# A change to a kernel

A Trainium2 kernel in raw Bass. Each change is traced through the code before it is run; then its result is given, and at the end why.

## The inputs

From the reference program:

~~~python
kernel_name = 'mk_seq_postln_d1_jaxref_r8_8ce2a7'
~~~

The reference program's inputs, by name, type and shape:

~~~text
L0_attn_x: float32 [8, 256, 256]
L0_attn_Wq1: float32 [256, 256]
L0_attn_Wq2: float32 [256, 256]
L0_attn_Wk: float32 [256, 256]
L0_attn_Wv: float32 [256, 256]
L0_attn_Wlam: float32 [256, 16]
L0_attn_Wo: float32 [256, 256]
L0_ffn_router_weight: float32 [8, 256]
L0_ffn_sh_gate: float32 [1024, 256]
L0_ffn_sh_up: float32 [1024, 256]
L0_ffn_sh_down: float32 [256, 1024]
L0_ffn_r_gate: float32 [128, 256]
L0_ffn_r_up: float32 [128, 256]
L0_ffn_r_down: float32 [256, 128]
~~~

## The kernel

This version passes the check below. Parts that the changes do not touch are left out, as marked.

~~~python
from contextlib import ExitStack
import concourse.bass as bass
from concourse import mybir
P = 128
B, T, D = 8, 256, 256
HEADS = 16
HEAD_DIM = D // HEADS
QHEADS = 2 * HEADS
INTER, MOE_INTER, ROUTED = 1024, 128, 8
TT = T // P
DK = D // P
FF_UNITS = (INTER + MOE_INTER) // P
SHARED_UNITS = INTER // P
QK_BLOCKS = 3 * D // P
Q_BLOCKS = 2 * D // P
QK_JOBS = QK_BLOCKS // 2
Q_JOBS = Q_BLOCKS // 2
BLOCK_HEADS = P // HEAD_DIM
PROJ_COLS = 4 * D + HEADS
Q_PARTS = (0, 0, 0, 1, 1, 2)
K_PARTS = (0, 1, 2, 0, 1, 0)
SLOTS = len(Q_PARTS)
STACK_LOADS = 2 * SLOTS
STACK_ROWS = SLOTS * HEAD_DIM
# ... lines 25 to 30 stand in the diff
SCALE_STEPS = 4
SCALE_GROUP, SCALE_UNIT = 3, 2
LAST_STEPS = 3
V_COLS = 32
RING = 3
STACKS = 2
X_SLOTS = 3
REST_SLOTS = 2
HALF = P // 2
Q_TILES = T // HALF
KEY_BLOCKS = D // P
# ... lines 42 to 50 stand in the diff
FF_SCORES = {0: 4, 2: 5, 4: 6}
PROJ_CHUNKS = QK_JOBS + 1
SEAM_UNITS = 2
W_PROJ = PROJ_CHUNKS
W_OUT = W_PROJ + 1
W_ROUTER = W_OUT + 1
SCALE = float(HEAD_DIM) ** -0.5
NEG = -3.0e38
EPS = 1e-5
F32 = mybir.dt.float32
F32R = mybir.dt.float32r
BF16 = mybir.dt.bfloat16
# ... lines 63 to 68 stand in the diff
            return ctx.enter_context(nc.sbuf_tensor(name, shape, dt))
        def sem(name):
            return ctx.enter_context(nc.semaphore(name))
        scratch = nc.dram_tensor("qk_parts_dram", [3, HEAD_DIM, BLOCK_HEADS, QK_JOBS, 2 * T], BF16, kind="Internal").ap()
        wp_hi, wp_lo = sb("wp_hi", [P, DK, PROJ_COLS], F32R), sb("wp_lo", [P, DK, PROJ_COLS], F32R)
        wo_hi, wo_lo = sb("wo_hi", [P, DK, D], F32R), sb("wo_lo", [P, DK, D], F32R)
        wg_hi, wg_lo = sb("wg_hi", [P, DK, 2 * FF_UNITS * P], F32R), sb("wg_lo", [P, DK, 2 * FF_UNITS * P], F32R)
        wd_hi, wd_lo = sb("wd_hi", [P, FF_UNITS, D], F32R), sb("wd_lo", [P, FF_UNITS, D], F32R)
        wr_hi, wr_lo = sb("wr_hi", [P, DK, P], F32R), sb("wr_lo", [P, DK, P], F32R)
        ident = sb("ident", [P, P])
        ident_b = sb("ident_b", [P, P], BF16)
        mask_b = sb("mask_b", [P, HALF], BF16)
# ... lines 81 to 84 left out
        q_stacks = [sb(f"q_stack{k}", [P, BLOCK_HEADS, Q_JOBS, 2 * T], BF16) for k in range(STACKS)]
        k_stacks = [sb(f"k_stack{k}", [P, BLOCK_HEADS, KEY_BLOCKS, T], BF16) for k in range(STACKS)]
# ... lines 87 to 89 left out
        neg_max = sb("neg_max", [P, HEADS, Q_TILES])
# ... lines 91 to 95 left out
        y2 = sb("y2", [P, D])
        yT_hi, yT_lo = sb("yT_hi", [P, DK, T], F32R), sb("yT_lo", [P, DK, T], F32R)
        xz = [sb(f"xz{k}", [P, TT, D]) for k in range(X_SLOTS)]
        x1T_hi, x1T_lo = sb("x1T_hi", [P, DK, T], F32R), sb("x1T_lo", [P, DK, T], F32R)
        ln_stats = sb("ln_stats", [P, 2, TT, 6])
        ln_mv = sb("ln_mv", [P, 2, TT, 2])
# ... lines 102 to 107 stand in the diff
        logitT = sb("logitT", [ROUTED, T])
        top8 = sb("top8", [P, TT, 8])
        comb = sb("comb", [P, 6, TT])
        mlp_out = sb("mlp_out", [P, 2 * TT, D])
# ... lines 112 to 114 left out
        wo_raw, wr_raw = xz[1][:, :, :], xz[2][:, :, 0:P]
        gu_cols = 2 * FF_UNITS * P
        yv_cols = GROUPS * T
        GU_PIECES = ((1, slice(0, gu_cols), prob_flat[:, DK * PROJ_COLS:DK * PROJ_COLS + gu_cols]),
                     (0, slice(0, yv_cols), yv[:, :, :].rearrange("p g t -> p (g t)")),
                     (0, slice(yv_cols, gu_cols), mlp_out[:, RING, 0:gu_cols - yv_cols]))
        DOWN_PIECES = ((slice(0, RING), mlp_out[:, 0:RING, :]), (slice(RING, 2 * RING), gate_t[:, :, :]),
# ... lines 122 to 127 stand in the diff
        ybank = [ctx.enter_context(nc.psum_tensor(f"ybank{k}", [P, 512], F32)) for k in range(2)]
# ... lines 129 to 134 stand in the diff
        wg_loaded = [sem(f"wg{n}_loaded") for n in range(len(GU_PIECES))]
        wd_loaded = [sem(f"wd{n}_loaded") for n in range(len(DOWN_PIECES))]
        parts_stored = [sem(f"parts{p}_stored") for p in range(3)]
        stack_loaded, max_loaded, out_stored = sem("stack_loaded"), sem("max_loaded"), sem("out_stored")
        consts_made, const_step = sem("consts_made"), sem("const_step")
        w_hi_done, w_lo_done = sem("w_hi_done"), sem("w_lo_done")
        mlp_w_hi_done, mlp_w_lo_done = sem("mlp_w_hi_done"), sem("mlp_w_lo_done")
# ... lines 142 to 147 stand in the diff
        y1_full, y2_full, y1_done, y2_done, y_done = (sem(n) for n in ("y1_full", "y2_full", "y1_done", "y2_done", "y_done"))
        yT_full, yT_hi_done, yT_lo_done, wo_full, z1_done = (sem(n) for n in ("yT_full", "yT_hi_done", "yT_lo_done", "wo_full", "z1_done"))
        x1_done, x1T_full, x1T_hi_done, x1T_lo_done = (sem(n) for n in ("x1_done", "x1T_full", "x1T_hi_done", "x1T_lo_done"))
        attn_step = sem("attn_step")
        norm1_scale, norm2_scale = sem("norm1_scale"), sem("norm2_scale")
        last_scale = sem("last_scale")
        gu_full, gate_th_done, gate_done, h_done, h_hi_done, h_lo_done = (sem(n) for n in ("gu_full", "gate_th_done", "gate_done", "h_done", "h_hi_done", "h_lo_done"))
        logitT_full, logitT_done, logit_full, top_done, top_exp_done = (sem(n) for n in ("logitT_full", "logitT_done", "logit_full", "top_done", "top_exp_done"))
        shared_full, routed_full, z2_shared_done, z2_done, out_done = (sem(n) for n in ("shared_full", "routed_full", "z2_shared_done", "z2_done", "out_done"))
        shared_copied, routed_copied = sem("shared_copied"), sem("routed_copied")
        last_shared_full, last_routed_full, last_shared_added, last_norm_step = (sem(n) for n in ("last_shared_full", "last_routed_full", "last_shared_added", "last_norm_step"))
        router_step, norm2_step = sem("router_step"), sem("norm2_step")
        ATTN_STEPS = 1 + 3 * TT + NORM1_STEPS
        def is_first(b):
            return b == 0
        def rest_slot(b, n):
            return rest[:, (b * QK_JOBS + n) % REST_SLOTS, :]
        def s_job(u):
# ... lines 166 to 171 stand in the diff
            return ap.rearrange("p (h i t) -> p h i t", h=2, i=Q_TILES)
        def part_order(p, n):
            view = "p (i h t) -> p h i t" if n < Q_JOBS else "p (h i t) -> p h i t"
            return parts[:, p, n, :].rearrange(view, h=2, i=Q_TILES)
        def qk_bank(b, n):
            return (ybank[0], ybank[1], misc if is_first(b) else ybank[0])[n]
        block = ctx.enter_context(nc.Block())
        @block.sync
        def _(sp):
            def load_xt(b):
                if not is_first(b):
                    sp.wait_ge(xt_hi_done, b)
                    sp.wait_ge(xt_lo_done, b)
                sp.dma_start(xt_raw[:, :, :], xT[b].rearrange("(k p) t -> p k t", p=P)).then_inc(xt_loaded, 16)
# ... lines 186 to 188 left out
            def store_parts(b, jobs):
                for n in jobs:
                    for p in range(3):
                        store_part(b, n, p)
            def load_stacks(b):
                if b >= STACKS:
                    sp.wait_ge(t_full, (b - STACKS + 1) * T_UNITS)
                for p in range(3):
                    sp.wait_ge(parts_stored[p], (b + 1) * (16 * QK_JOBS))
                    for s in range(SLOTS):
                        rows = slice(s, STACK_ROWS, SLOTS)
# ... lines 200 to 203 left out
            def load_max(b):
                for p, made in enumerate((max_h_done, max_l_done)):
                    sp.wait_ge(made, b + 1)
                    sp.dma_start(q_stacks[b % STACKS][STACK_ROWS + p:STACK_ROWS + p + 1, :, :, :], max_parts[:, p, :]).then_inc(max_loaded, 16)
            def load_x(b):
                if b >= X_SLOTS:
                    sp.wait_ge(out_stored, (b - X_SLOTS + 1) * 16)
                elif b > 0:
                    sp.wait_ge(w_lo_done, W_ROUTER)
                sp.dma_start(xz[b % X_SLOTS][:, :, :], x[b].rearrange("(t p) d -> p t d", p=P)).then_inc(x_loaded, 16)
# ... lines 214 to 219 stand in the diff
                    store_parts(i + 1, range(QK_JOBS))
                if i + 2 < B:
                    load_xt(i + 2)
                load_max(i)
                if has_next:
                    load_stacks(i + 1)
                if is_first(i):
                    for n, (units, raw) in enumerate(DOWN_PIECES):
                        sp.dma_start(raw, w_down.rearrange("(n p) d -> p n d", p=P)[:, units, :]).then_inc(wd_loaded[n], 16)
                if has_last:
                    store_out(i - 2)
            load_xt(0)
            for c in range(PROJ_CHUNKS):
                cols = proj_chunk(c)
                sp.dma_start(wp_raw[:, :, cols], w_proj[:, cols].rearrange("(k p) n -> p k n", p=P)).then_inc(wp_loaded[c], 16)
# ... lines 235 to 246 stand in the diff
            for t in range(TT):
                sp.wait_ge(out_done, (B - 1) * TT + t + 1)
                sp.dma_start(out[B - 1, t * P:(t + 1) * P, :], xz[(B - 1) % X_SLOTS][:, t, :]).then_inc(out_stored, 16)
# ... lines 250 to 269 stand in the diff
                pool.affine_select(out=half, in_=half, compare_op=ALU.is_ge, fill=NEG, base=0,
# ... lines 271 to 276 stand in the diff
            def rest_part(b, n):
                pool.wait_ge(qk_raw_done, (b - 1) * QK_JOBS + n + 1)
                pool.wait_ge(qk_h_done, b * QK_JOBS + n + 1)
                raw = psum_order(rest_slot(b, n))
                pool.tensor_tensor(raw, raw, part_order(0, n), ALU.subtract).then_inc(qk_rest_done, 1)
            def first_scale(b):
                base = b * SCALE_STEPS
# ... lines 284 to 292 left out
            def second_scale(b):
# ... lines 294 to 296 left out
                pool.tensor_scalar(ln_t[:, 1, 0, :], ln_mv[:, 1, :, 1], 1.0, EPS, ALU.mult, ALU.add).then_inc(norm2_scale, 1)
                pool.wait_ge(norm2_scale, 2 * b + 1)
                pool.tensor_tensor(ln_t[:, 1, 1, :], ln_t[:, 1, 0, :], minus_half[:, :], ALU.pow).then_inc(norm2_scale, 1)
            def third_part(b, n):
                if not is_first(b):
# ... lines 302 to 310 stand in the diff
                    pool.tensor_tensor(h_lo[:, n, :], h_full[:, n % RING, :], h_hi[:, n, :].bitcast(F32),
                                       ALU.subtract).then_inc(h_lo_done, 1)
            def causal(b, groups):
                for g in groups:
                    first = prob[:, g % RING, 0:2, 0:T].rearrange("p x (i c) -> p x i c", i=2)
                    last = prob[:, g % RING, 2, :].rearrange("p (x i c) -> p x i c", x=2, i=2)
                    for units, v in ((2, first), (3, last)):
                        pool.wait_ge(exp_done, b * T_UNITS + 3 * g + units)
                        pool.affine_select(out=v, in_=v, compare_op=ALU.is_ge, fill=0.0, base=0,
                                           pattern=[[0, 2], [HALF, 2], [0, 2], [1, HALF]], channel_multiplier=-1).then_inc(causal_done, 1)
# ... lines 321 to 329 left out
            def iteration(i, has_next, has_prev, has_last):
# ... lines 331 to 353 left out
                if has_prev:
                    h_rests(i - 1, range(FF_Y0, FF_UNITS))
                if is_first(i):
                    for n, (units, raw) in enumerate(DOWN_PIECES):
# ... lines 358 to 363 stand in the diff
            h_rests(B - 1, range(SCALE_UNIT))
            second_scale(B - 2)
            h_rests(B - 1, range(SCALE_UNIT, FF_UNITS))
            for t in range(TT):
                one = slice(t, t + 1)
# ... lines 369 to 371 left out
                pool.tensor_scalar(ln_t[:, 1, 0, one], ln_mv[:, 1, t, 1:2], 1.0, EPS, ALU.mult, ALU.add).then_inc(last_scale, 1)
                pool.wait_ge(last_scale, 2 * t + 1)
                pool.tensor_tensor(ln_t[:, 1, 1, one], ln_t[:, 1, 0, one], minus_half[:, one], ALU.pow).then_inc(last_scale, 1)
        @block.scalar
        def _(act):
            def copy(o, i):
                return nc.scalar.activation(o, i, ACT.Copy)
# ... lines 379 to 384 stand in the diff
                copy(rest_slot(b, n), qk_bank(b, n)[:, :]).then_inc(qk_raw_done, 1)
            def first_part(b, n):
                act.wait_ge(qk_full, b * QK_JOBS + n + 1)
                if not is_first(b):
                    act.wait_ge(parts_stored[0], b * (16 * QK_JOBS))
                copy(part_order(0, n), psum_order(qk_bank(b, n)[:, :])).then_inc(qk_h_done, 1)
            def second_part(b, n):
                act.wait_ge(qk_rest_done, b * QK_JOBS + n + 1)
                if not is_first(b):
                    act.wait_ge(parts_stored[1], b * (16 * QK_JOBS))
                copy(part_order(1, n), psum_order(rest_slot(b, n))).then_inc(qk_m_done, 1)
# ... lines 396 to 399 left out
            def max_first(b):
                act.wait_ge(maxT_full, b + 1)
                if not is_first(b):
                    act.wait_ge(max_loaded, b * (16 * MAX_PARTS))
                copy(max_parts[:, 0, :], misc[0:HEADS * Q_TILES, 0:P]).then_inc(max_h_done, 1)
            def exps(b, g, units=range(3)):
                for u in units:
                    act.wait_ge(t_full, b * T_UNITS + 3 * g + u + 1)
                    if u == 0 and g >= RING:
                        act.wait_ge(pv_full, b * GROUPS + g - RING + 1)
                    act.activation(prob[:, g % RING, u, :], ring[u][:, :], ACT.Exp, scale=SCALE).then_inc(exp_done, 1)
# ... lines 411 to 417 stand in the diff
            def h_first(b, n):
                act.wait_ge(h_done, b * FF_UNITS + n + 1)
                copy(h_hi[:, n, :], h_full[:, n % RING, :]).then_inc(h_hi_done, 1)
# ... lines 421 to 428 left out
            def first_norm(b):
                act.wait_ge(norm1_scale, (b + 1) * SCALE_STEPS)
                z = xz[b % X_SLOTS]
                for t in range(TT):
                    act.activation(z[:, t, :], z[:, t, :], ACT.Identity, bias=ln_shift[:, t:t + 1],
                                   scale=ln_t[:, 0, 1, t:t + 1]).then_inc(x1_done, 1)
# ... lines 435 to 456 left out
            def iteration(i, has_next, has_prev, has_last):
# ... lines 458 to 480 left out
                if has_prev:
                    router_exp(i - 1)
                    mlp_units(i - 1, (FF_FIRST,))
                max_first(i)
# ... lines 485 to 491 stand in the diff
                    gate_tanh(i - 1, FF_SCORES[0])
                for g in range(1, GROUPS):
                    exps(i, g)
                    if has_prev and g in FF_SCORES:
# ... lines 496 to 510 left out
                if has_next:
                    values(i + 1, 1)
            def split_weight(hi, raw, loaded, done=w_hi_done):
                act.wait_ge(loaded, 16)
                copy(hi, raw).then_inc(done, 1)
# ... lines 516 to 535 stand in the diff
            x1T_first(B - 1)
            router(B - 1, ybank[1])
            mlp_units(B - 1, range(1))
# ... lines 539 to 542 left out
        def _(pe):
# ... lines 544 to 547 left out
            def qk_job(b, n):
                if n == 0:
                    pe.wait_ge(xt_hi_done, b + 1)
                    pe.wait_ge(xt_lo_done, b + 1)
                if is_first(b):
                    pe.wait_ge(w_hi_done, n + 1)
                    pe.wait_ge(w_lo_done, n + 1)
                elif n == QK_JOBS - 1:
                    pe.wait_ge(qk_raw_done, (b - 1) * QK_JOBS + 1)
                    pe.wait_ge(qk_h_done, b * QK_JOBS + 1)
# ... lines 558 to 563 stand in the diff
                    pe.wait_ge(y2_done, (b - 1) * TT)
                for h in range(2):
                    f = slice((2 * n + h) * P, (2 * n + h + 1) * P)
                    for k in range(DK):
                        mm = product(qk_bank(b, n)[:, h * T:(h + 1) * T], wp_hi[:, k, f], wp_lo[:, k, f],
                                     xt_hi[:, k, :], xt_lo[:, k, :], k == 0, k == DK - 1)
                mm.then_inc(qk_full, 1)
            def v_job(b, t):
                q = slice(t * P, (t + 1) * P)
                w = slice(3 * D, PROJ_COLS)
                for k in range(DK):
                    mm = product(ring[1 + t][:, 0:D + HEADS], xt_hi[:, k, q], xt_lo[:, k, q], wp_hi[:, k, w], wp_lo[:, k, w],
                                 k == 0, k == DK - 1)
                mm.then_inc(v_full, 1)
            def keys_of(b, rows, n, tokens):
                block, row = divmod(n, BLOCK_HEADS)
                return k_stacks[b % STACKS][rows, row, block, tokens]
            def q_pair(b, rows, n, columns):
                block, row = divmod(n, BLOCK_HEADS)
                return q_stacks[b % STACKS][rows, row, block, columns]
            def s_unit(b, u):
                if u == 0:
                    if not is_first(b):
                        pe.wait_ge(exp_done, b * T_UNITS - RING + 1)
# ... lines 588 to 594 stand in the diff
                pe.matmul(o[:, :, keys - HALF:keys], ident_b[:, :], mask_b[:, :].unsqueeze(1).to_broadcast([P, len(columns), HALF]),
                          start=True, stop=False, skip_group_check=True)
                rows = slice(0, STACK_ROWS)
                for j, c in enumerate(columns):
                    row, block = spot(c)
# ... lines 600 to 607 stand in the diff
                mm.then_inc(maxT_full, 1)
# ... lines 609 to 616 stand in the diff
                        n = 2 * g + u
                        mm = pe.matmul(ring[u][:, :], keys_of(b, rows, n, slice(0, P)), q_pair(b, rows, n, slice(0, 2 * T)), start=True, stop=True)
                    else:
                        for j in range(2):
                            n = 2 * g + j
                            mm = pe.matmul(ring[u][:, j * T:(j + 1) * T], keys_of(b, rows, n, slice(P, T)), q_pair(b, rows, n, slice(T, 2 * T)),
                                           start=True, stop=True)
                    mm.then_inc(t_full, 1)
# ... lines 625 to 676 left out
            def x1T_job(b):
                pe.wait_ge(yT_lo_done, b + 1)
                for t in range(TT):
                    pe.wait_ge(x1_done, b * TT + t + 1)
                    for k in range(DK):
                        mm = pe.transpose(misc[:, k * T + t * P:k * T + (t + 1) * P], xz[b % X_SLOTS][:, t, k * P:(k + 1) * P], ident[:, :])
                mm.then_inc(x1T_full, 1)
            def gu_units(b, units, router_first=True):
                for n in units:
# ... lines 686 to 694 left out
                            pe.wait_ge(top_done, (b + 1) * TT)
                        else:
                            pe.wait_ge(z2_shared_done, b)
# ... lines 698 to 704 stand in the diff
                            mm = product(ff[n % 2][:, j * T:(j + 1) * T], wg_hi[:, k, f], wg_lo[:, k, f], x1T_hi[:, k, :], x1T_lo[:, k, :],
                                         k == 0, k == DK - 1)
                    mm.then_inc(gu_full, 1)
            def router_job(b, bank=ff[0]):
# ... lines 709 to 715 left out
                for k in range(DK):
                    mm = product(bank[:, 0:T], wr_hi[:, k, :], wr_lo[:, k, :], x1T_hi[:, k, :], x1T_lo[:, k, :], k == 0, k == DK - 1)
# ... lines 718 to 731 left out
            def shared_chunk(b, c, bank=ff[1]):
# ... lines 733 to 736 left out
                mm = down(bank, t, range(n, n + half), 0, SHARED_UNITS - 1)
                if c == DOWN_CHUNKS - 1:
                    mm.then_inc(shared_full, 1)
            def routed_job(b, bank=ff[0]):
# ... lines 741 to 743 left out
                for t in range(TT):
                    mm = down(bank, t, range(SHARED_UNITS, FF_UNITS), SHARED_UNITS, FF_UNITS - 1)
                mm.then_inc(routed_full, 1)
            def first_scores(b):
                pe.wait_ge(stack_loaded, (b + 1) * (16 * STACK_LOADS))
                for u in range(SEAM_UNITS):
# ... lines 750 to 759 stand in the diff
                        qk_job(i + 1, QK_AT.index(u))
                    if has_last and u in SHARED_AT:
                        shared_chunk(i - 2, SHARED_AT.index(u))
                    if has_prev and u == X1T_AT:
# ... lines 764 to 768 left out
                    if has_prev and u == LOGIT_AT:
                        logit_job(i - 1)
                if has_prev:
                    gu_units(i - 1, (FF_FIRST,))
# ... lines 773 to 778 stand in the diff
                        t_group(i, g)
                    if g in FF_SCORES and has_prev:
                        gu_units(i - 1, (FF_SCORES[g],))
                    if g >= 2:
                        pv_group(i, g - 2, has_next)
# ... lines 784 to 789 left out
                if has_next:
                    v_job(i + 1, 0)
                yT_job(i)
                if has_next:
                    v_job(i + 1, 1)
                    first_scores(i + 1)
# ... lines 796 to 806 stand in the diff
                shared_chunk(B - 2, c)
            routed_job(B - 2, ring[1])
            x1T_job(B - 1)
# ... lines 810 to 822 left out
        def _(dve):
# ... lines 824 to 838 left out
            def split_xt(b):
                dve.wait_ge(xt_hi_done, b + 1)
                dve.tensor_tensor(xt_lo[:, :, :], xt_raw[:, :, :], xt_hi[:, :, :].bitcast(F32), ALU.subtract).then_inc(xt_lo_done, 1)
            def qk_rest(b, n):
                dve.wait_ge(qk_h_done, b * QK_JOBS + n + 1)
                if n >= REST_SLOTS:
# ... lines 845 to 855 stand in the diff
            def mlp_unit(b, n):
                dve.wait_ge(gate_th_done, b * FF_UNITS + n + 1)
                dve.scalar_tensor_tensor(gate_t[:, n % RING, :], gate_t[:, n % RING, :], 1.0, ff[n % 2][:, 0:T], ALU.add,
                                         ALU.mult).then_inc(gate_done, 1)
                dve.wait_ge(gate_done, b * FF_UNITS + n + 1)
                if n >= RING:
                    dve.wait_ge(h_lo_done, b * FF_UNITS + n - RING + 1)
# ... lines 863 to 867 left out
            def normalize_y(b, t, step, settle):
                def heads(bank):
# ... lines 870 to 939 left out
            def last_tile(t, step, settle):
# ... lines 941 to 943 left out
                dve.tensor_tensor(z, last_shared[t][:, t * D:(t + 1) * D], z, ALU.add).then_inc(last_shared_added, 1)
# ... lines 945 to 947 left out
                step(dve.scalar_tensor_tensor(z, last_routed[t][:, t * D:(t + 1) * D], comb[:, 5, one], z, ALU.mult, ALU.add))
                settle()
                step(dve.bn_stats(ln_stats[:, 1, t, :], z))
                settle()
# ... lines 952 to 957 stand in the diff
                norm2 = stepper(norm2_step, (i - 2) * LN_STEPS)
# ... lines 959 to 969 stand in the diff
                            x1T_second(i - 1)
                        if u - 1 == LOGIT_AT:
                            router_top(i - 1, router_steps[0])
# ... lines 973 to 978 stand in the diff
                        mlp_unit(i - 1, n)
                        if n == FF_MAX[0]:
                            router_sum(i - 1, *router_steps)
                if has_prev:
# ... lines 983 to 989 stand in the diff
                    if has_last:
                        if g == 0:
                            second_norm_start(i - 2, *norm2)
                        elif g == SCALE_GROUP + 2:
# ... lines 994 to 998 left out
                if has_prev:
                    mlp_unit(i - 1, FF_Y1)
                yT_second(i)
                if i + 1 < B:
                    for u in range(SEAM_UNITS):
# ... lines 1004 to 1026 stand in the diff
            norm_mean(0, *first)
            x1T_second(B - 1)
            add_shared(B - 2)
            add_routed(B - 2, ring[1])
# ... lines 1031 to 1069 left out
~~~

## The check

Each version is built for the chip and then run in the instruction-level simulator with its race detector on. The run must end, and the outputs must be finite and agree with the reference within bounds. A version can fail by a data race, a semaphore race, a deadlock, NaN or inf, wrong values, a read of memory that it has not written, or a refusal by the build. The simulator fills memory that was never written with NaN and refuses most reads of bytes that still belong to an earlier tile.

## Change 1, to the kernel above

~~~diff
--- before.py
+++ after.py
@@ -25,6 +25,7 @@
 MAX_PARTS = 2
 GROUPS = 8
 CONSTS = 6
+PARITIES = 2
 ROUTER_STEPS = 5
 LN_STEPS = 2 * TT
 NORM1_STEPS = LN_STEPS
@@ -42,9 +43,17 @@
 S_TILE_HEADS = (8, 4, 2, 2)
 S_JOBS = tuple((i, j) for i, heads in enumerate(S_TILE_HEADS) for j in range(HEADS // heads))
 S_UNITS = len(S_JOBS)
+ROW_GROUP = 32
+FIRST_HEADS = HEADS * ROW_GROUP // P
+FIRST_TILE_HEADS = (4, 4, 2, 2)
+FIRST_JOBS = tuple((i, g * FIRST_HEADS + j * heads, heads) for i, heads in enumerate(FIRST_TILE_HEADS)
+                   for j in range(FIRST_HEADS // heads) for g in range(P // ROW_GROUP))
+FIRST_UNITS = len(FIRST_JOBS)
+FIRST_PAIRS = FIRST_UNITS // 2
 T_UNITS = 3 * GROUPS
 DOWN_CHUNKS = 4
 QK_AT = (3, 6, 10)
+FIRST_V_AT, FIRST_QK_AT = 1, (3, 5, 7)
 X1T_AT, ROUTER_AT, LOGIT_AT = 11, 15, 19
 SHARED_AT, ROUTED_AT = (1, 5, 8, 12), 18
 FF_FIRST, FF_MAX, FF_Y0, FF_Y1 = 0, range(1, 4), 7, 8
@@ -63,6 +72,7 @@
 ALU = mybir.AluOpType
 ACT = mybir.ActivationFunctionType
 AX_X = mybir.AxisListType.X
+AXES_XY = mybir.AxisListType.XY
 def build_layer(nc, x, xT, w_proj, w_out, w_gu, w_down, w_router, out):
     with ExitStack() as ctx:
         def sb(name, shape, dt=F32):
@@ -102,6 +112,7 @@
         ln_t = sb("ln_t", [P, 2, 3, TT])
         ln_shift = sb("ln_shift", [P, TT])
         minus_half = sb("minus_half", [P, TT])
+        parity = sb("parity", [P, PARITIES])
         gate_t = sb("gate_t", [P, RING, T])
         h_full = sb("h_full", [P, RING, T])
         h_hi, h_lo = sb("h_hi", [P, FF_UNITS, T], F32R), sb("h_lo", [P, FF_UNITS, T], F32R)
@@ -122,6 +133,9 @@
                        (slice(2 * RING, FF_UNITS), h_full[:, :, :]))
         W_GATE_UP = len(GU_PIECES)
         W_DOWN = W_GATE_UP + len(DOWN_PIECES)
+        spare = q_stacks[1][:, :, :, :].rearrange("p r n t -> p (r n t)").bitcast(F32)
+        q_first = spare[:, 0:Q_JOBS * 2 * T].rearrange("p (n t) -> p n t", n=Q_JOBS)
+        k_first = spare[:, Q_JOBS * 2 * T:Q_JOBS * 2 * T + PARITIES * KEY_BLOCKS * T].rearrange("p (x n t) -> p x n t", x=PARITIES, n=KEY_BLOCKS)
         def proj_chunk(c):
             return slice(c * 2 * P, (c + 1) * 2 * P if c < QK_JOBS else PROJ_COLS)
         ring = [ctx.enter_context(nc.psum_tensor(f"ring{k}", [P, 512], F32)) for k in range(RING)]
@@ -129,6 +143,7 @@
         misc = ctx.enter_context(nc.psum_tensor("misc", [P, 512], F32))
         ff = [ctx.enter_context(nc.psum_tensor(f"ff{k}", [P, 512], F32)) for k in range(2)]
         last_shared, last_routed = (ring[0], ring[1]), (ring[2], ybank[1])
+        first_banks = ((ff[0], ff[1]), (ring[0], misc))
         xt_loaded, x_loaded = sem("xt_loaded"), sem("x_loaded")
         wp_loaded = [sem(f"wp{c}_loaded") for c in range(PROJ_CHUNKS)]
         wo_loaded, wr_loaded = sem("wo_loaded"), sem("wr_loaded")
@@ -142,6 +157,7 @@
         xt_hi_done, xt_lo_done = sem("xt_hi_done"), sem("xt_lo_done")
         qk_full, qk_raw_done, qk_h_done, qk_rest_done, qk_m_done, qk_l_done = (sem(n) for n in ("qk_full", "qk_raw_done", "qk_h_done", "qk_rest_done", "qk_m_done", "qk_l_done"))
         v_full, v_copied, v_done = sem("v_full"), sem("v_copied"), sem("v_done")
+        parity_made, q_first_done, k_first_done, prob_raw_done = (sem(n) for n in ("parity_made", "q_first_done", "k_first_done", "prob_raw_done"))
         s_full, max_done = sem("s_full"), sem("max_done")
         maxT_full, max_h_done, max_l_done = sem("maxT_full"), sem("max_h_done"), sem("max_l_done")
         t_full, exp_done, causal_done, pv_full, yv_done = (sem(n) for n in ("t_full", "exp_done", "causal_done", "pv_full", "yv_done"))
@@ -166,6 +182,10 @@
             i, j = S_JOBS[u]
             heads = S_TILE_HEADS[i]
             return i, range(j * heads, (j + 1) * heads), (i + 1) * HALF
+        def units_before(b):
+            return 0 if is_first(b) else FIRST_UNITS + (b - 1) * S_UNITS
+        def first_bank(u):
+            return first_banks[u // 2 % 2][u % 2]
         def spot(column):
             return divmod(column, Q_JOBS)
         def psum_order(ap):
@@ -214,6 +234,9 @@
             def store_out(b):
                 sp.wait_ge(out_done, (b + 1) * TT)
                 sp.dma_start(out[b].rearrange("(t p) d -> p t d", p=P), xz[b % X_SLOTS][:, :, :]).then_inc(out_stored, 16)
+            def load_gate_up(n):
+                k, cols, raw = GU_PIECES[n]
+                sp.dma_start(raw, w_gu[k * P:(k + 1) * P, cols]).then_inc(wg_loaded[n], 16)
             def iteration(i, has_next=True, has_last=True):
                 load_x(i)
                 if has_next:
@@ -235,12 +258,13 @@
             sp.dma_start(wo_raw, w_out.rearrange("(k p) n -> p k n", p=P)).then_inc(wo_loaded, 16)
             sp.wait_ge(consts_made, 1)
             sp.dma_start(wr_raw[:, :, 0:ROUTED], w_router.rearrange("(k p) n -> p k n", p=P)).then_inc(wr_loaded, 16)
-            for n, (k, cols, raw) in enumerate(GU_PIECES):
-                sp.dma_start(raw, w_gu[k * P:(k + 1) * P, cols]).then_inc(wg_loaded[n], 16)
+            load_gate_up(0)
+            load_xt(1)
             for n, p in ((0, 0), (1, 0), (0, 1), (2, 0), (1, 1), (2, 1), (0, 2), (1, 2), (2, 2)):
                 store_part(0, n, p)
-            load_xt(1)
             load_stacks(0)
+            for n in range(1, len(GU_PIECES)):
+                load_gate_up(n)
             for i in range(B):
                 iteration(i, has_next=i + 1 < B, has_last=i >= 2)
             store_out(B - 2)
@@ -250,20 +274,18 @@
             sp.wait_ge(out_stored, 16 * (B - 1 + TT))
         @block.gpsimd
         def _(pool):
+            pool.memset(ident[:, :], 0.0).then_inc(const_step, 1)
+            pool.memset(ident_b[:, :], 0.0).then_inc(const_step, 1)
             pool.memset(xz[2][:, :, :], 0.0).then_inc(consts_made, 1)
             pool.wait_ge(consts_made, 1)
-            for k_stack in k_stacks:
-                pool.memset(k_stack[STACK_ROWS:STACK_ROWS + MAX_PARTS, :, :, :], 1.0).then_inc(const_step, 1)
-            pool.wait_ge(const_step, STACKS)
-            pool.memset(ident[:, :], 0.0).then_inc(const_step, 1)
-            pool.memset(ident_b[:, :], 0.0).then_inc(const_step, 1)
+            pool.wait_ge(const_step, 2)
+            for m in (ident, ident_b):
+                pool.affine_select(out=m[:, :], in_=m[:, :], compare_op=ALU.not_equal, fill=1.0, base=0,
+                                   pattern=[[-1, P]], channel_multiplier=1).then_inc(consts_made, 1)
             pool.memset(mask_b[:, :], 0.0).then_inc(const_step, 1)
             pool.memset(v_ones[:, :, :, HEAD_DIM:V_COLS], 0.0).then_inc(const_step, 1)
             pool.memset(minus_half[:, :], -0.5).then_inc(const_step, 1)
-            pool.wait_ge(const_step, STACKS + 5)
-            for m in (ident, ident_b):
-                pool.affine_select(out=m[:, :], in_=m[:, :], compare_op=ALU.not_equal, fill=1.0, base=0,
-                                   pattern=[[-1, P]], channel_multiplier=1).then_inc(consts_made, 1)
+            pool.wait_ge(const_step, 5)
             for h in range(2):
                 pool.wait_ge(consts_made, 3 + h)
                 half = mask_b[h * HALF:(h + 1) * HALF, :]
@@ -271,6 +293,10 @@
                                    pattern=[[-1, HALF]], channel_multiplier=1).then_inc(consts_made, 1)
             pool.wait_ge(consts_made, CONSTS - 1)
             pool.memset(v_ones[:, :, :, HEAD_DIM:HEAD_DIM + 1], 1.0).then_inc(consts_made, 1)
+            pool.wait_ge(consts_made, CONSTS)
+            for k_stack in k_stacks:
+                pool.memset(k_stack[STACK_ROWS:STACK_ROWS + MAX_PARTS, :, :, :], 1.0).then_inc(const_step, 1)
+            pool.wait_ge(const_step, 5 + STACKS)
             def split_xt(b):
                 pool.wait_ge(xt_hi_done, b + 1)
                 pool.tensor_tensor(xt_lo[:, :, :], xt_raw[:, :, :], xt_hi[:, :, :].bitcast(F32), ALU.subtract).then_inc(xt_lo_done, 1)
@@ -302,9 +328,9 @@
                     pool.wait_ge(parts_stored[2], b * (16 * QK_JOBS))
                 pool.wait_ge(qk_m_done, b * QK_JOBS + n + 1)
                 pool.tensor_tensor(part_order(2, n), psum_order(rest_slot(b, n)), part_order(1, n), ALU.subtract).then_inc(qk_l_done, 1)
-            def split_weight(n, lo, raw, hi):
+            def split_weight(n, lo, raw, hi, done=mlp_w_lo_done):
                 pool.wait_ge(mlp_w_hi_done, n)
-                pool.tensor_tensor(lo, raw, hi.bitcast(F32), ALU.subtract).then_inc(mlp_w_lo_done, 1)
+                pool.tensor_tensor(lo, raw, hi.bitcast(F32), ALU.subtract).then_inc(done, 1)
             def h_rests(b, units):
                 for n in units:
                     pool.wait_ge(h_hi_done, b * FF_UNITS + n + 1)
@@ -358,6 +384,8 @@
                         split_weight(W_GATE_UP + n + 1, wd_lo[:, units, :], raw, wd_hi[:, units, :])
             for n in range(QK_JOBS):
                 third_part(0, n)
+            k, cols, raw = GU_PIECES[0]
+            split_weight(1, wg_lo[:, k, cols], raw, wg_hi[:, k, cols], prob_raw_done)
             for i in range(B):
                 iteration(i, i + 1 < B, i >= 1, i >= 2)
             first_scale(B - 1)
@@ -379,6 +407,15 @@
             def split_xt(b):
                 act.wait_ge(xt_loaded, (b + 1) * 16)
                 copy(xt_hi[:, :, :], xt_raw[:, :, :]).then_inc(xt_hi_done, 1)
+            def first_query(n):
+                act.wait_ge(qk_full, n + 1)
+                copy(q_first[:, n, :].rearrange("p (i h t) -> p h i t", h=2, i=Q_TILES), psum_order(qk_bank(0, n)[:, :])).then_inc(q_first_done, 1)
+            def first_keys():
+                act.wait_ge(qk_full, QK_JOBS)
+                act.wait_ge(parity_made, PARITIES)
+                for x in range(PARITIES):
+                    act.activation(k_first[:, x, :, :], qk_bank(0, QK_JOBS - 1)[:, :].rearrange("p (n t) -> p n t", n=KEY_BLOCKS), ACT.Copy,
+                                   scale=parity[:, x:x + 1]).then_inc(k_first_done, 1)
             def raw_part(b, n):
                 act.wait_ge(qk_full, b * QK_JOBS + n + 1)
                 act.wait_ge(qk_l_done, b * QK_JOBS + n + 1 - REST_SLOTS)
@@ -411,7 +448,7 @@
             def gate_tanh(b, n):
                 act.wait_ge(gu_full, b * FF_UNITS + n + 1)
                 if is_first(b) and n == 0:
-                    act.wait_ge(mlp_w_lo_done, W_DOWN)
+                    act.wait_ge(mlp_w_lo_done, W_DOWN - 1)
                 if n >= RING:
                     act.wait_ge(h_done, b * FF_UNITS + n - RING + 1)
                 act.activation(gate_t[:, n % RING, :], ff[n % 2][:, 0:T], ACT.Tanh, scale=0.5).then_inc(gate_th_done, 1)
@@ -485,7 +522,10 @@
                 if has_prev:
                     mlp_units(i - 1, FF_MAX)
                 if is_first(i):
-                    act.wait_ge(mlp_w_lo_done, 1)
+                    for n, (k, cols, raw) in enumerate(GU_PIECES[1:]):
+                        split_weight(wg_hi[:, k, cols], raw, wg_loaded[n + 1], mlp_w_hi_done)
+                    act.wait_ge(w_lo_done, W_PROJ)
+                    act.wait_ge(prob_raw_done, 1)
                 exps(i, 0)
                 if has_prev:
                     h_first(i - 1, FF_MAX[-1])
@@ -516,20 +556,22 @@
             split_xt(0)
             for c in range(QK_JOBS):
                 split_weight(wp_hi[:, :, proj_chunk(c)], wp_raw[:, :, proj_chunk(c)], wp_loaded[c])
-                if c > 0:
-                    first_part(0, c - 1)
+            first_part(0, 0)
+            first_query(0)
             split_weight(wp_hi[:, :, proj_chunk(QK_JOBS)], wp_raw[:, :, proj_chunk(QK_JOBS)], wp_loaded[QK_JOBS])
-            second_part(0, 0)
+            first_part(0, 1)
+            first_query(1)
+            first_keys()
             first_part(0, QK_JOBS - 1)
-            for n in range(1, QK_JOBS):
+            for n in range(QK_JOBS):
                 second_part(0, n)
             act.wait_ge(consts_made, CONSTS)
             for t in range(TT):
                 values(0, t)
+            k, cols, raw = GU_PIECES[0]
+            split_weight(wg_hi[:, k, cols], raw, wg_loaded[0], mlp_w_hi_done)
             split_weight(wo_hi[:, :, :], wo_raw, wo_loaded)
             split_weight(wr_hi[:, :, :], wr_raw, wr_loaded)
-            for n, (k, cols, raw) in enumerate(GU_PIECES):
-                split_weight(wg_hi[:, k, cols], raw, wg_loaded[n], mlp_w_hi_done)
             for i in range(B):
                 iteration(i, i + 1 < B, i >= 1, i >= 2)
             first_norm(B - 1)
@@ -558,6 +600,7 @@
                 elif b == 1:
                     pe.wait_ge(qk_h_done, n + 1)
                     pe.wait_ge(qk_rest_done, n + 1)
+                    pe.wait_ge(q_first_done, n + 1)
                 elif n == 0:
                     pe.wait_ge(z1_done, b - 1)
                 else:
@@ -588,7 +631,7 @@
                 elif u < RING:
                     pe.wait_ge(v_done, b * TT + u)
                 else:
-                    pe.wait_ge(max_done, b * S_UNITS + u - RING + 1)
+                    pe.wait_ge(max_done, units_before(b) + u - RING + 1)
                 bank = ring[u % RING]
                 i, columns, keys = s_job(u)
                 o = bank[:, 0:len(columns) * keys].rearrange("p (h k) -> p h k", k=keys)
@@ -600,8 +643,34 @@
                     mm = pe.matmul(o[:, j, :], q_stacks[b % STACKS][rows, row, block, i * P:(i + 1) * P], k_stacks[b % STACKS][rows, row, block, 0:keys],
                                    start=False, stop=True, skip_group_check=True)
                 mm.then_inc(s_full, 1)
+            def first_pair(n):
+                pair = range(2 * n, 2 * n + 2)
+                if n == 0:
+                    pe.wait_ge(q_first_done, Q_JOBS)
+                    pe.wait_ge(k_first_done, PARITIES)
+                elif n == 1:
+                    pe.wait_ge(qk_h_done, QK_JOBS)
+                    pe.wait_ge(qk_rest_done, QK_JOBS)
+                else:
+                    pe.wait_ge(max_done, 2 * n - 2)
+                for u in pair:
+                    i, first, heads = FIRST_JOBS[u]
+                    keys = (i + 1) * HALF
+                    o = first_bank(u)[:, 0:heads * keys].rearrange("p (h k) -> p h k", k=keys)
+                    pe.matmul(o[:, :, keys - HALF:keys], ident_b[:, :], mask_b[:, :].unsqueeze(1).to_broadcast([P, heads, HALF]),
+                              start=True, stop=False, skip_group_check=True)
+                i, _, heads = FIRST_JOBS[2 * n]
+                keys = (i + 1) * HALF
+                for j in range(heads):
+                    for u in pair:
+                        row, block = spot(FIRST_JOBS[u][1] + j)
+                        rows = slice(row // 2 * ROW_GROUP, (row // 2 + 1) * ROW_GROUP)
+                        mm = pe.matmul(first_bank(u)[:, j * keys:(j + 1) * keys], q_first[rows, block, i * P:(i + 1) * P],
+                                       k_first[rows, row % PARITIES, block, 0:keys], start=False, stop=True, skip_group_check=True)
+                        if j == heads - 1:
+                            mm.then_inc(s_full, 1)
             def max_job(b, has_prev):
-                pe.wait_ge(max_done, b * S_UNITS + S_UNITS)
+                pe.wait_ge(max_done, units_before(b + 1))
                 if has_prev:
                     pe.wait_ge(x1T_lo_done, b)
                 mm = pe.transpose(misc[0:HEADS * Q_TILES, 0:P], neg_max[:, :, :].rearrange("p c i -> p (c i)"), ident[:, :])
@@ -609,8 +678,11 @@
             def t_group(b, g):
                 rows = slice(0, STACK_ROWS + MAX_PARTS)
                 for u in range(3):
-                    if g == 0:
-                        pe.wait_ge(max_done, b * S_UNITS + S_UNITS - RING + u + 1)
+                    if g == 0 and is_first(b):
+                        pe.wait_ge(max_done, FIRST_UNITS)
+                        pe.wait_ge(v_done, TT)
+                    elif g == 0:
+                        pe.wait_ge(max_done, units_before(b + 1) - RING + u + 1)
                     else:
                         pe.wait_ge(exp_done, b * T_UNITS + 3 * (g - 1) + u + 1)
                     if u < 2:
@@ -698,7 +770,8 @@
                     if n > 1:
                         pe.wait_ge(h_done, b * FF_UNITS + n - 1)
                     if is_first(b) and n == 0:
-                        pe.wait_ge(mlp_w_lo_done, W_GATE_UP)
+                        pe.wait_ge(prob_raw_done, 1)
+                        pe.wait_ge(mlp_w_lo_done, W_GATE_UP - 1)
                     for j in range(2):
                         f = slice((2 * n + j) * P, (2 * n + j + 1) * P)
                         for k in range(DK):
@@ -750,10 +823,18 @@
                     s_unit(b, u)
             def iteration(i, has_next, has_prev, has_last):
                 if i == 2:
-                    pe.wait_ge(mlp_w_lo_done, W_DOWN)
-                if not has_prev:
-                    first_scores(i)
-                for u in range(S_UNITS):
+                    pe.wait_ge(mlp_w_lo_done, W_DOWN - 1)
+                for n in range(0 if has_prev else FIRST_PAIRS):
+                    first_pair(n)
+                    if n == FIRST_V_AT:
+                        pe.wait_ge(w_hi_done, W_PROJ)
+                        pe.wait_ge(w_lo_done, W_PROJ)
+                        pe.wait_ge(consts_made, CONSTS)
+                        for t in range(TT):
+                            v_job(0, t)
+                    if n in FIRST_QK_AT:
+                        qk_job(1, FIRST_QK_AT.index(n))
+                for u in range(S_UNITS if has_prev else 0):
                     if u >= SEAM_UNITS:
                         s_unit(i, u)
                     if has_next and u in QK_AT:
@@ -773,6 +854,8 @@
                 max_job(i, has_prev)
                 if has_prev:
                     gu_units(i - 1, FF_MAX)
+                if not has_prev:
+                    pe.wait_ge(stack_loaded, 16 * STACK_LOADS)
                 pe.wait_ge(max_loaded, (i + 1) * (16 * MAX_PARTS))
                 for g in range(GROUPS + 2):
                     if g < GROUPS:
@@ -796,11 +879,7 @@
                 wo_job(i)
             for n in range(QK_JOBS):
                 qk_job(0, n)
-            pe.wait_ge(w_hi_done, W_PROJ)
-            pe.wait_ge(w_lo_done, W_PROJ)
-            for t in range(TT):
-                v_job(0, t)
-            pe.wait_ge(consts_made, CONSTS)
+            pe.wait_ge(consts_made, CONSTS - 1)
             for i in range(B):
                 iteration(i, i + 1 < B, i >= 1, i >= 2)
             for c in range(DOWN_CHUNKS - 1):
@@ -845,11 +924,23 @@
                     dve.wait_ge(qk_l_done, n + 1 - REST_SLOTS)
                 dve.tensor_tensor(psum_order(rest_slot(b, n)), psum_order(qk_bank(b, n)[:, :]), part_order(0, n), ALU.subtract).then_inc(qk_rest_done, 1)
             def row_max(b, u):
-                dve.wait_ge(s_full, b * S_UNITS + u + 1)
+                dve.wait_ge(s_full, units_before(b) + u + 1)
                 i, columns, keys = s_job(u)
                 dve.tensor_reduce(neg_max[:, columns.start:columns.stop, i], ring[u % RING][:, 0:len(columns) * keys].rearrange("p (h k) -> p h k", k=keys),
                                   AX_X, ALU.max,
                                   negate=True).then_inc(max_done, 1)
+            def first_max(u):
+                dve.wait_ge(s_full, u + 1)
+                i, first, heads = FIRST_JOBS[u]
+                keys = (i + 1) * HALF
+                dve.tensor_reduce(neg_max[:, first:first + heads, i], first_bank(u)[:, 0:heads * keys].rearrange("p (h k) -> p h k", k=keys),
+                                  AX_X, ALU.max,
+                                  negate=True).then_inc(max_done, 1)
+            def make_parity():
+                dve.wait_ge(consts_made, 2)
+                for x in range(PARITIES):
+                    dve.tensor_reduce(parity[:, x:x + 1], ident[:, :].rearrange("p (g x d) -> p x g d", x=PARITIES, d=HEAD_DIM)[:, x, :, :],
+                                      AXES_XY, ALU.add).then_inc(parity_made, 1)
             def max_second(b):
                 dve.wait_ge(max_h_done, b + 1)
                 dve.tensor_tensor(max_parts[:, 1, :], misc[0:HEADS * Q_TILES, 0:P], max_parts[:, 0, :], ALU.subtract).then_inc(max_l_done, 1)
@@ -952,6 +1043,12 @@
                 step(dve.bn_aggr(ln_mv[:, 1, t, :], ln_stats[:, 1, t, :]))
                 dve.wait_ge(last_scale, 2 * (t + 1))
                 dve.tensor_scalar(z, z, ln_mv[:, 1, t, 0:1], ln_t[:, 1, 1, one], ALU.subtract, ALU.mult).then_inc(out_done, 1)
+            def split_weight(n, lo, raw, hi):
+                dve.wait_ge(w_hi_done, n)
+                dve.tensor_tensor(lo, raw, hi.bitcast(F32), ALU.subtract).then_inc(w_lo_done, 1)
+            def split_mlp_weight(n, lo, raw, hi):
+                dve.wait_ge(mlp_w_hi_done, n)
+                dve.tensor_tensor(lo, raw, hi.bitcast(F32), ALU.subtract).then_inc(mlp_w_lo_done, 1)
             def iteration(i, has_prev, has_last):
                 attn = stepper(attn_step, i * ATTN_STEPS)
                 router_steps = stepper(router_step, (i - 1) * ROUTER_STEPS)
@@ -959,11 +1056,11 @@
                 if has_prev:
                     before = stepper(attn_step, i * ATTN_STEPS - NORM1_STEPS + TT)
                 if not has_prev:
-                    for u in range(SEAM_UNITS):
-                        row_max(i, u)
+                    for u in range(FIRST_UNITS):
+                        first_max(u)
                 else:
                     norm_mean(0, *before)
-                for u in range(SEAM_UNITS, S_UNITS):
+                for u in range(SEAM_UNITS, S_UNITS if has_prev else SEAM_UNITS):
                     row_max(i, u)
                     if has_prev:
                         if u - 2 == X1T_AT:
@@ -973,6 +1070,12 @@
                 if has_prev:
                     mlp_unit(i - 1, FF_FIRST)
                 max_second(i)
+                if not has_prev:
+                    split_weight(W_OUT, wo_lo[:, :, :], wo_raw, wo_hi[:, :, :])
+                    split_weight(W_ROUTER, wr_lo[:, :, :], wr_raw, wr_hi[:, :, :])
+                    for n, (k, cols, raw) in enumerate(GU_PIECES[1:]):
+                        split_mlp_weight(n + 2, wg_lo[:, k, cols], raw, wg_hi[:, k, cols])
+                    dve.wait_ge(v_done, TT)
                 attn[0](dve.tensor_scalar(lam[:, :, :], lam_th[:, :, :], 0.5, 0.5, ALU.mult, ALU.add))
                 if has_prev:
                     for n in FF_MAX:
@@ -983,7 +1086,7 @@
                     mlp_unit(i - 1, FF_SCORES[0])
                 for g in range(GROUPS):
                     if g == 0 and is_first(i):
-                        dve.wait_ge(mlp_w_lo_done, W_GATE_UP)
+                        dve.wait_ge(mlp_w_lo_done, W_GATE_UP - 1)
                     if has_prev and g + 1 in FF_SCORES:
                         mlp_unit(i - 1, FF_SCORES[g + 1])
                     evacuate_pv(i, g)
@@ -1004,23 +1107,15 @@
                         row_max(i + 1, u)
                 add_input(i)
                 norm_stats(0, xz[i % X_SLOTS], *attn)
-            def split_weight(n, lo, raw, hi):
-                dve.wait_ge(w_hi_done, n)
-                dve.tensor_tensor(lo, raw, hi.bitcast(F32), ALU.subtract).then_inc(w_lo_done, 1)
-            def split_mlp_weight(n, lo, raw, hi):
-                dve.wait_ge(mlp_w_hi_done, n)
-                dve.tensor_tensor(lo, raw, hi.bitcast(F32), ALU.subtract).then_inc(mlp_w_lo_done, 1)
             split_xt(0)
             for c in range(QK_JOBS):
                 split_weight(c + 1, wp_lo[:, :, proj_chunk(c)], wp_raw[:, :, proj_chunk(c)], wp_hi[:, :, proj_chunk(c)])
-                if c > 0:
-                    qk_rest(0, c - 1)
+                if c == 1:
+                    make_parity()
+            qk_rest(0, 0)
             split_weight(W_PROJ, wp_lo[:, :, proj_chunk(QK_JOBS)], wp_raw[:, :, proj_chunk(QK_JOBS)], wp_hi[:, :, proj_chunk(QK_JOBS)])
-            qk_rest(0, QK_JOBS - 1)
-            split_weight(W_OUT, wo_lo[:, :, :], wo_raw, wo_hi[:, :, :])
-            split_weight(W_ROUTER, wr_lo[:, :, :], wr_raw, wr_hi[:, :, :])
-            for n, (k, cols, raw) in enumerate(GU_PIECES):
-                split_mlp_weight(n + 1, wg_lo[:, k, cols], raw, wg_hi[:, k, cols])
+            for n in range(1, QK_JOBS):
+                qk_rest(0, n)
             for i in range(B):
                 iteration(i, i >= 1, i >= 2)
             first = stepper(attn_step, B * ATTN_STEPS - NORM1_STEPS + TT)
~~~

### Trace

1. Hunks in order.
- Constants: `FIRST_JOBS`, `FIRST_V_AT`, `FIRST_QK_AT`, `PARITIES`, `AXES_XY`.
- New tile `parity`; `q_first`/`k_first` are F32 views of `q_stacks[1]`; `first_banks` names ff0, ff1, ring0, misc; four new semaphores; `units_before`, `first_bank`.
- SP: `load_xt(1)` moves before the part stores, gate-up pieces 1 and 2 after `load_stacks(0)`.
- Pool: constants reordered, k_stack ones last; `split_weight` gains `done`, and piece 0 signals `prob_raw_done`.
- ACT: `first_query`, `first_keys`; weight splits move; `gate_tanh`'s wait becomes `W_DOWN - 1`.
- PE: `first_pair` replaces batch 0's `s_unit`; `v_job(0)` and `qk_job(1)` move inside it; `max_done` bases change.
- DVE: `first_max`, `make_parity`; out, router and gate-up low splits move after `max_second(0)`.

2. Sizes. BLOCK_HEADS=8 and Q_JOBS=2, so a q_stack row holds 8·2·512=8192 bf16, or 4096 fp32. `q_first` takes 0..1023 and `k_first` (2·2·256) takes 1024..2047. Both fit. SBUF growth is `parity` alone, 8 bytes a partition.

3. Jobs. FIRST_HEADS=16·32/128=4. Tiles i=0 and 1 give 4 units each, i=2 and 3 give 8 each: 24 units, 12 pairs. Widths are 4·64=256, 4·128=512, 2·192=384, 2·256=512, all within one bank. The heads written are g·4+j·heads onward, so every `neg_max[:, c, i]` is filled: the last unit, 23, is i=3, heads 14..15.

4. Are the right rows multiplied? `spot(c)` is divmod(c,2), so group g's heads have rows 2g and 2g+1, and `row // 2` is g. The 32 partitions hold two heads; `k_first` parity zeroes the other. `make_parity` sums ident over columns with (col//16)%2==x, giving 1 where (p//16)%2==x. The q view `(i h t)` matches `i * P:(i + 1) * P`, and k's h is the block. The operands agree with the stacked form.

5. Accumulation. The mask matmul with `start=True` clears the bank and sets bits on the last 64 columns per head. Later `start=False` products overwrite the clear columns and add on the set ones, as the Trainium skill's PSUM page gives the rule. M is 128 in both, so all quadrants agree. The alternating products lie in two row groups but in different banks, which that page requires of concurrent row tiles. Row start 96 is one of the four starts the TensorE page allows.

6. Bank reuse. Pair 0 uses ff0/ff1, new at that time. Pair 1 uses ring0 and misc; misc held `qk_bank(0,2)`, read by `first_keys`, `first_part(0,2)` and `qk_rest(0,2)`. Pair 0 waits `k_first_done` 2; pair 1 waits `qk_h_done` 3 and `qk_rest_done` 3. Pair n≥2 waits `max_done >= 2n-2`: pair 2 needs units 0,1 (2), pair 7 units up to 11 (12), pair 11 up to 19 (20). Exact.

7. Do ybank0/1 get overwritten under `first_query`? `qk_job(1, n)` for n=0,1 gains `q_first_done, n + 1`. For n=2 the bank is ybank0 again, guarded by `qk_raw_done` 1 and `qk_h_done` 4.

8. ACT and DVE on one bank: `first_part(0,0)` raises `qk_h_done`, then `first_query(0)` reads ybank0; DVE's `qk_rest(0,0)` waits only for `qk_h_done` 1 and also reads ybank0. Nothing orders these two reads, nor the same pair on ybank1. Is it a fault? No bytes change, so it is no ordinary data race and the values stand in a memory model. The Trainium skill's PSUM page does say that ScalarE and VectorE reads of one bank × quadrant at once raise a collision on silicon. `first_keys` on misc is free of this, since `qk_rest(0,2)` waits for the later `first_part(0,2)`. Whether the detector counts read against read is not settled by the code; this stays open as a risk.

9. Can `q_stacks[1]` be overwritten under `q_first`? `load_stacks(1)` has no `t_full` wait. SP runs `load_max(0)` just before it, which waits `max_h_done` 1; that follows `maxT_full`, then `max_job`'s `max_done` 24. Every first product is read by then. Closed.

10. k_stack ones now come after `consts_made` reaches 6. Who orders them before `t_group(0,0)` reads rows 0:98? Pool waits `const_step` 5+2=7 and only then runs `third_part`, which raises `qk_l_done`. Third-part storage, whose body is partly left out, feeds `parts_stored[2]`, then `stack_loaded`, which PE now awaits before the groups. `const_step` sums: ident, ident_b, mask, v_ones, minus_half =5, then 7. `consts_made`: xz[2]=1, ident=2, ident_b=3, masks=4,5, ones=6. `make_parity` at 2 gets ident; PE's `CONSTS - 1` gets mask and both idents.

11. Startup cycle? ACT reaches `values(0,t)` after second parts. `qk_rest(0,2)` needs `qk_l_done` 1, which needs `qk_m_done` 1 from `second_part(0,0)`, whose own wait is only `qk_rest_done` 1. All available. Pair 1 then passes, `v_job(0)` waits four hi and four lo splits, all before DVE's iteration, and fills ring1/ring2. ACT then splits piece 0, whose load SP issued before any store. Pool's `split_weight(1, ...)` follows, and iteration 0 can split xt(1). `qk_job(1,0)` at pair 3 needs that; no unit before it depends on batch 1. The ACT lines 458 to 480 are left out.

12. xt reuse: ACT's `split_xt(1)` overwrites xt_hi. ACT has passed `values(0,t)`, hence `v_full`, so the old reads are done. Pool writes xt_lo after `xt_hi_done` 2. `load_xt(1)` waits hi and lo of batch 0.

13. Weights. `mlp_w_lo_done` now has DVE 2 plus Pool 3 =5=`W_DOWN - 1`; `W_GATE_UP - 1`=2. DVE's wait of 2 follows its own two. Piece 0 has its own semaphore, awaited by ACT before `exps(0,0)` overwrites prob and by PE in `gu_units`. `mlp_w_hi_done` 2 and 3 match `n + 2`. DVE writes yv only after its low split. `load_x(1)` awaits `W_ROUTER`; `max_second` precedes those splits, but `max_second(0)` depends on `max_job` and not on x(1), so no cycle.

14. Ring handover: `t_group(0,0)` waits `max_done` 24 (ring0) and `v_done` 2 (ring1, ring2). For b=1, `units_before(1)`=24 and S_UNITS=22; group 0 waits 44, 45, 46, as the old formula shifted. DVE waits `v_done` before `lam_th`, replacing the removed ordering through PE.

15. Weighing: the arithmetic, counts and aliases close. The riskiest new access is `q_first` in `q_stacks[1]`, closed by `load_max`'s `sp.wait_ge(made, b + 1)`. What remains is the read-against-read overlap of step 8, and legality of `ACT.Copy` with a per-partition scale, for which the ScalarE page gives pointer scale as an ordinary operand. The forecast is a pass.

Verdict before the run: it passes the check (chance of passing: 77 in 100).

### Result

The version failed with a data race.

~~~text
PsumBankConflict: PSUM bank conflict (core 0): DVE READ(ybank0) and the earlier Activation READ(ybank0) both use PSUM bank 3, partitions 0-31, and nothing orders them: the earlier instruction is Activation instruction #6 and engine DVE is only synchronized with Activation instructions through #5.
Prior Instruction I-1157 : ACT Activation wait:S[qk_full]>=1 out=[dt.float32@q_stack1_set:[[4096, 128], [64, 2], [128, 4], [1, 64]]] in=[dt.float32@ybank0_set:[[512, 128], [1, 512]], 0, 1, 0] func=ActivationFunctionType.Copy  update:S[q_first_done]++1
Current Instruction I-6826 : DVE TensorTensor wait:S[qk_h_done]>=1 out=[dt.float32@rest_set:[[1024, 128], [1, 512]]] in=[dt.float32@ybank0_set:[[512, 128], [1, 512]], dt.bfloat16@parts_set:[[4608, 128], [64, 2], [128, 4], [1, 64]]] op=AluOpType.subtract  update:S[qk_rest_done]++1
~~~

## Trying a fix

Step 8 found this fault: ACT #6 is `first_query(0)` on ybank0, while DVE's `qk_rest(0, 0)` waits only for `qk_h_done` 1, raised by #5. The same slip stands on ybank1. A wait on `q_first_done` for both query jobs orders the reads and keeps ACT's order.

~~~diff
--- before.py
+++ after.py
@@ -920,4 +920,6 @@
                 dve.tensor_tensor(xt_lo[:, :, :], xt_raw[:, :, :], xt_hi[:, :, :].bitcast(F32), ALU.subtract).then_inc(xt_lo_done, 1)
             def qk_rest(b, n):
+                if n < Q_JOBS:
+                    dve.wait_ge(q_first_done, n + 1)
                 dve.wait_ge(qk_h_done, b * QK_JOBS + n + 1)
                 if n >= REST_SLOTS:
~~~

DVE calls `qk_rest` only for batch 0 in the printed lines, so counts 1 and 2 match `first_query(0)` and `first_query(1)`. Neither query waits on a `qk_rest`, so no cycle arises; misc is already ordered by `qk_h_done` 3. No space or increment changes. The remaining risk is a second fault later in the reordered start, mainly in lines left out, which the first stop could have hidden. Chance of passing: 80 in 100.

The patched version failed with a data race.

~~~text
RaceCondition: Single-core race (core 0)
WRITE(qk_parts_dram) without proper synchronization with prior op READ(qk_parts_dram) that updates stack_loaded to 64, but this WRITE only waited on stack_loaded >= 0. Both are SDMA packets (numbered per (queue, engine) ring, over the whole run, in the order their producers registered them): prior is packets on HWDGE queue of SP (qSPDynamicHW) engines 0,1,2,3,4,5,6,7,8,9,10,11,12,13,14,15 (#21 on engine 0); current is packets on HWDGE queue of SP (qSPDynamicHW) engines 0,1,2,3,4,5,6,7 (#33 on engine 0): the two DMAs spray these bytes over their engines differently (or the simulator does not kn [cut]
[cut]
~~~

### A second try, on top of the first

The bank conflict is gone; a fault it hid now shows. The prior READ of `qk_parts_dram` raises `stack_loaded` to 64, the fourth of batch 0's 12 stack loads (192 in all). The current WRITE, likely a `store_part(1, n, p)`, has waited for 0 of them; the message is cut. Formerly `first_scores(0)` awaited all 192 before `qk_job(1, n)` could run, so batch 1's stores came later. The change moved `qk_job(1, ...)` into the `first_pair` loop and PE's `stack_loaded` wait behind `max_job`. SP's queue order does not help: the DMAs spread differently over engines. A wait by SP before `store_parts(i + 1, ...)` orders the writes and leaves the early scores free. It also puts `load_stacks(1)`'s increments after the 192 that PE awaits.

~~~diff
--- before.py
+++ after.py
@@ -241,4 +241,5 @@
                 load_x(i)
                 if has_next:
+                    sp.wait_ge(stack_loaded, (i + 1) * (16 * STACK_LOADS))
                     store_parts(i + 1, range(QK_JOBS))
                 if i + 2 < B:
~~~

SP issues `load_stacks(0)` before iteration 0, and each later `load_stacks(i)` one iteration earlier, so the count of 192 per batch is always reachable and the wait closes no cycle. Later increments are ordered after it. For i of 1 and more `first_scores(i)` already implied the order. The `parts` tile keeps its own waits on `parts_stored`. A further hidden race among the moved weight splits or in left-out lines is the remaining risk. Chance of passing: 77 in 100.

The patched version passed the check.

The run confirms both waits together: the bank conflict is gone after the first, the DRAM race after the second. The patched version was not run on a chip. The second try's `store_part(1, n, p)` rests on a left-out body. The patch cures both faults and keeps the early scores; SP's `load_xt(2)` and `load_max(0)` now also stand behind the new wait.

## Why change 1 failed

Two rules decide the case. One is on the Trainium skill's PSUM page: two engines may not access one bank and quadrant at once, reads included, so such accesses must be ordered. In the printed lines before the change, ACT read batch 0's products in ybank0 and ybank1 only in `first_part`, and `qk_rest` waited for it.

The other concerns DMAs. Within one ring a later packet's write comes after an earlier packet's read, but nothing is ordered across engines, and two DMAs may spread the same bytes over different ones. Where the engines differ, the overwrite must be ordered after the reads' completion, as here by a wait for their full count, its own or through another engine's wait.

A run on a chip would go wrong if the bank reads overlap: the page measured ScalarE read against VectorE read as an error on every execute of its campaign, and colliding readers mostly get wrong data. On `scratch`, a store of batch 1 that landed before a stack load had read its bytes would put its parts into batch 0's stacks.

The trace in hindsight. Step 8 found the exact pair but did not call it a fault: "No bytes change, so it is no ordinary data race". It left open whether read against read counts. The PSUM page it cited says "reads against reads included", and the check's data race includes a bank conflict. Step 15 then weighed this as a mere risk, although no semaphore in the code orders the two reads.

No step asked when the DRAM tensor `scratch` may be overwritten, so step 15's list of what remains was short. Step 10 noted that PE "now awaits" `stack_loaded` before the groups, but not what the old, earlier wait had also held back. Step 11 followed `qk_job(1, 0)` for a cycle only. The second run showed the race that this left.

The job counts of step 3, the bank-reuse waits of step 6 and the handover numbers of step 14 hold.

To carry over. When a change adds an access to a PSUM bank, check that semaphores order it before or after every access of another engine to the same bank and quadrant, reads included. A wait on an increment raised before the new access does not cover it. When it moves work ahead of a wait, list everything that the wait held back, DMA overwrites included.
